# A change to a kernel

A Trainium2 kernel in Tile for eight cores. Each change is traced through the code before it is run; then its result is given, and at the end why.

## The inputs

From the reference program:

~~~python
kernel_name = 'mk_decoder_postln_d1_seqx_r8_79860c'
~~~

The reference program's inputs, by name, type and shape, before any split over the cores:

~~~text
x: bfloat16 [16, 56, 512]
ctx_4096: bfloat16 [16, 1500, 512]
L0_attn_norm_w: bfloat16 [512]
L0_attn_in_proj_w: bfloat16 [18560, 512]
L0_attn_conv_w: bfloat16 [10240, 4]
L0_attn_conv_b: bfloat16 [10240]
L0_attn_dt_bias: bfloat16 [128]
L0_attn_A_log: bfloat16 [128]
L0_attn_Dp: bfloat16 [128]
L0_attn_gnorm_w: bfloat16 [8192]
L0_attn_out_proj_w: bfloat16 [512, 8192]
L0_ffn_W_base: bfloat16 [512, 512]
L0_ffn_b_base: bfloat16 [512]
L0_ffn_W_router: bfloat16 [8, 512]
L0_ffn_lora_A: bfloat16 [8, 16, 512]
L0_ffn_lora_B: bfloat16 [8, 512, 16]
~~~

## The kernel

This version passes the check below. Parts that the changes do not touch are left out, as marked.

~~~python
from concourse import bass, mybir
from concourse.kernels.custom_comms.mesh import tile_mesh_alltoall_device
AF = mybir.ActivationFunctionType
OP = mybir.AluOpType
AX = mybir.AxisListType
ET = mybir.EngineType
bf = mybir.dt.bfloat16
f32 = mybir.dt.float32
GROUPS = [list(range(8))]
EPS = 1e-5
LNEXP = "natural_log_exp_and_others"
def input_shard_spec():
    return {}
def kernel(tc, ins, outs):
    nc = tc.nc
    V, A, G, T, SY = nc.vector, nc.scalar, nc.gpsimd, nc.tensor, nc.sync
    ins = {k: v[tuple(slice(None) for _ in v.shape)] for k, v in ins.items()}
    x = ins["x"]
    ctx = ins["ctx_4096"]
    W = ins["L0_attn_in_proj_w"]
    out = outs[0]
    with (
        tc.tile_pool(name="const", bufs=1) as cp,
        tc.tile_pool(name="work", bufs=2) as wp,
        tc.tile_pool(name="psum", bufs=8, space=bass.MemoryType.PSUM) as pp,
        tc.manual_schedule(engines={ET.PE, ET.Activation, ET.DVE, ET.Pool, ET.SP}),
    ):
        def ps(shape, dt=f32, name="ps"):
            return pp.tile(shape, dt, name=name, tag="ps")
        ones = cp.tile([128, 512], bf, name="ones")
        V.memset(ones[:], 1.0)
        ident = cp.tile([128, 128], bf, name="ident")
        G.memset(ident[:], 0.0)
        U = cp.tile([112, 112], bf, name="U")
        V.memset(U[:], 1.0)
        mCB = cp.tile([112, 112], bf, name="mCB")
        V.memset(mCB[:], 1.0)
        epsc = cp.tile([128, 1], f32, name="epsc")
        V.memset(epsc[:], EPS)
        one1 = cp.tile([1, 1], f32, name="one1")
        V.memset(one1[:], 1.0)
        nX = 6
        Xs = [cp.tile([128, 8, 60], bf, name=f"X{i}") for i in range(nX)]
# ... lines 44 to 46 left out
        def warm(n):
            for _ in range(n):
                T.matmul(junk[:], lhsT=ones[:, 0:128], rhs=ones[:], start=True, stop=True)
        warm(9)
        nw = cp.tile([128, 4], bf, name="nw")
        A.dma_start(out=nw[:], in_=ins["L0_attn_norm_w"].rearrange("(k p) -> p k", p=128))
        xT = [cp.tile([128, 4, 448], bf, name=f"xT{h}") for h in range(2)]
        xn = cp.tile([128, 4, 448], bf, name="xn")
        def load_xT(h):
            SY.dma_start_transpose(out=xT[h][:], in_=x[8 * h : 8 * h + 8].rearrange("b s d -> (b s) d"))
        load_xT(0)
        pid = nc.sync.partition_id()
        def loadT(name, row0, n):
            t = cp.tile([128, 4, n], bf, name=name)
            SY.dma_start_transpose(out=t[:], in_=W[bass.ds(row0, n), :])
            return t
        WB = loadT("WB", pid * 128 + 16384, 128)
        load_xT(1)
        Wdt = loadT("Wdt", pid * 16 + 18432, 16)
        WC = loadT("WC", pid * 128 + 17408, 128)
# ... lines 67 to 71 left out
        WoT = cp.tile([128, 8, 512], bf, name="WoT")
        SY.dma_start_transpose(out=WoT[:], in_=ins["L0_attn_out_proj_w"][:, bass.ds(pid * 1024, 1024)])
        KT = [cp.tile([128, 4, 1504], bf, name=f"KT{h}") for h in range(2)]
        KTt = [cp.tile([128, 4, 16], bf, name=f"KTt{h}") for h in range(2)]
        Mraw = cp.tile([128, 4 * 1792], bf, name="Mraw")
        M = [Mraw[0:112, q * 1792 : (q + 1) * 1792].rearrange("p (a i) -> p a i", a=16) for q in range(4)]
        VV0 = cp.tile([128, 2, 6, 512], bf, name="VV0")
        VV = [VV0[:], Mraw[:, 0:6144].rearrange("p (g c d) -> p g c d", g=2, c=6)]
        xo = cp.tile([128, 512], bf, name="xo")
        RA = cp.tile([128, 4, 144], bf, name="RA")
        WbT = cp.tile([128, 4, 512], bf, name="WbT")
        LB = cp.tile([128, 512], bf, name="LB")
# ... lines 84 to 87 left out
        SY.dma_start_transpose(out=RA[:, :, 0:128], in_=ins["L0_ffn_lora_A"].rearrange("e r d -> (e r) d"))
        SY.dma_start_transpose(out=WbT[:], in_=ins["L0_ffn_W_base"][:, :])
# ... lines 90 to 95 left out
        cw = cp.tile([128, 10, 4], bf, name="cw")
        cb = cp.tile([128, 10], bf, name="cb")
# ... lines 98 to 100 left out
        alog = cp.tile([112, 16], bf, name="alog")
        G.dma_start(out=alog[:], in_=ins["L0_attn_A_log"][bass.ds(pidg * 16, 16)].unsqueeze(0).to_broadcast([112, 16]))
        dtb = cp.tile([112, 16], bf, name="dtb")
        G.dma_start(out=dtb[:], in_=ins["L0_attn_dt_bias"][bass.ds(pidg * 16, 16)].unsqueeze(0).to_broadcast([112, 16]))
        G.dma_start(out=cw[:, 0:8, :], in_=cwd[bass.ds(pidg * 1024, 1024), :].rearrange("(k p) f -> p k f", p=128))
        diag = [cp.tile([128, 4, 128], bf, name=f"diag{j}") for j in range(10)]
        def mk_diag(eng, j):
            eng.tensor_tensor(
                out=diag[j][:],
                in0=ident[:].unsqueeze(1).to_broadcast([128, 4, 128]),
                in1=cw[:, j, :].unsqueeze(2).to_broadcast([128, 4, 128]),
                op=OP.mult,
            )
# ... lines 114 to 118 left out
        dpt = cp.tile([128, 8], bf, name="dpt")
        dps = ins["L0_attn_Dp"][bass.ds(pidg * 16, 16)].rearrange("(k two) -> two k", two=2)
        for i in range(2):
            G.dma_start(out=dpt[64 * i : 64 * i + 64, :], in_=dps[i : i + 1, :].to_broadcast([64, 8]))
        gw = cp.tile([128, 8], bf, name="gw")
        G.dma_start(out=gw[:], in_=ins["L0_attn_gnorm_w"][bass.ds(pidg * 1024, 1024)].rearrange("(k p) -> p k", p=128))
        nwf = cp.tile([128, 4], f32, name="nwf")
        cwf = cp.tile([128, 10, 4], f32, name="cwf")
        cbf = cp.tile([128, 10], f32, name="cbf")
        gwf = cp.tile([128, 8], f32, name="gwf")
        dpf = cp.tile([128, 8], f32, name="dpf")
        triX = cp.tile([112, 56, 16], bf, name="triX")
        ident2 = cp.tile([128, 128], bf, name="ident2")
        Aneg = cp.tile([112, 16], f32, name="Aneg")
        SI = cp.tile([128, 64], bf, name="SI")
        SIf = cp.tile([128, 64], f32, name="SIf")
        SW = cp.tile([128, 128], f32, name="SW")
        bb = cp.tile([1, 512], bf, name="bb")
        dt = [cp.tile([112, 4, 16], f32, name=f"dt{h}") for h in range(2)]
        rsb = [cp.tile([128, 448], f32, name=f"rsb{h}") for h in range(2)]
        L = cp.tile([112, 4, 16, 56], bf, name="L")
        send = cp.tile([128, 8, 4, 56], bf, name="send")
        recvs = [cp.tile([128, 8, 4, 56], bf, name=f"recv{h}") for h in range(2)]
        hT = xT
        s2 = cp.tile([128, 4, 448], bf, name="s2")
        am1 = [t[0:112, 2 * i : 2 * i + 2, :].rearrange("p a b -> p (a b)").rearrange("p (i a) -> p i a", a=16) for t in (xn, s2) for i in range(2)]
        def rms_scale(h):
            p = ps([128, 448])
            for d in range(4):
                T.matmul(p[:], lhsT=ones[:, 0:128], rhs=s2[:, d, :], start=d == 0, stop=d == 3)
            A.activation(out=rsb[h][:], in_=p[:], func=AF.Ln, scale=1.0 / 512, bias=epsc[:])
            A.activation(out=rsb[h][:], in_=rsb[h][:], func=AF.Exp, scale=-0.5)
        def dt_mm(src):
            p = ps([112, 4, 16])
            for q in range(4):
                for d in range(4):
                    T.matmul(p[:, q, :], lhsT=src[:, d, q * 112 : q * 112 + 112], rhs=Wdt[:, d, :], start=d == 0, stop=d == 3)
            return p
        def dts(h, p, rst=None):
            z = wp.tile([112, 4, 16], f32, name="z")
            if rst is not None:
                V.tensor_tensor(out=z[:], in0=p[:], in1=rst[:].unsqueeze(2).to_broadcast([112, 4, 16]), op=OP.mult)
                V.tensor_tensor(out=z[:], in0=z[:], in1=dtb[:].unsqueeze(1).to_broadcast([112, 4, 16]), op=OP.add)
            else:
                V.tensor_tensor(out=z[:], in0=p[:], in1=dtb[:].unsqueeze(1).to_broadcast([112, 4, 16]), op=OP.add)
            az = wp.tile([112, 4, 16], f32, name="az")
# ... lines 165 to 168 left out
            aa = wp.tile([112, 4, 16], bf, name="aa")
            V.tensor_tensor(out=aa[:], in0=dt[h][:], in1=Aneg[:].unsqueeze(1).to_broadcast([112, 4, 16]), op=OP.mult)
            return aa
        def seg(q, aa, eng, am=None):
            if am is None:
                am = wp.tile([112, 56, 16], bf, name="am")[:]
            eng.tensor_tensor(
                out=am,
                in0=aa[:, q, :].unsqueeze(1).to_broadcast([112, 56, 16]),
                in1=triX[:],
                op=OP.mult,
            )
            return am
        def seg_exp(q, am):
            for e in range(2):
                p = ps([112, 8, 56])
                T.matmul(p[:], lhsT=U[:], rhs=am.rearrange("p i a -> p a i")[:, e * 8 : e * 8 + 8, :], start=True, stop=True)
                A.activation(out=L[:, q, e * 8 : e * 8 + 8, :], in_=p[:], func=AF.Exp)
        st = {}
        xctr = [0]
        def wsel(kind):
            if kind == "B":
                return WB, 0, 8
            if kind == "C":
                return WC, 0, 9
            return Wh[kind // 2], (kind % 2) * 128, kind
        def proj(src, w, c0):
            p = ps([128, 448])
            for d in range(4):
                T.matmul(p[:], lhsT=w[:, d, c0 : c0 + 128], rhs=src[:, d, :], start=d == 0, stop=d == 3)
            return p
        def s_proj(it, raw=False):
            h, kind = it
            w, c0, j = wsel(kind)
            p = proj(xn if raw else hT[h], w, c0)
            X = Xs[xctr[0] % nX]
            xctr[0] += 1
            src = p[:].rearrange("p (b t) -> p b t", b=8)
            if raw:
                V.tensor_tensor(out=X[:, :, 4:60], in0=src, in1=rsb[0][:].rearrange("p (b t) -> p b t", b=8), op=OP.mult)
            else:
                A.copy(out=X[:, :, 4:60], in_=src)
            st[it] = {"X": X}
        def s_conv(it):
            h, kind = it
            _, _, j = wsel(kind)
            X = st[it]["X"]
            if it in DVE_CONV:
                acc = wp.tile([128, 8, 56], f32, name="acc")
# ... lines 218 to 227 left out
        def s_silu(it):
            h, kind = it
            j = wsel(kind)[2]
            hid = wp.tile([128, 448], bf, name="hid", bufs=7)
            A.activation(out=hid[:], in_=st[it].pop("pc"), func=AF.Silu, bias=cbf[:, j : j + 1])
            st[it]["hid"] = hid
        def s_gate(it):
            h, k = it
            pg = proj(hT[h], Wg[k // 2], (k % 2) * 128)
            sg = wp.tile([128, 448], bf, name="sg", bufs=6)
            A.activation(out=sg[:], in_=pg[:], func=AF.Silu)
            st[it]["sg"] = sg
        def s_tr(it):
            h, k = it
            hid = st[it]["hid"]
            pt = ps([112, 4, 128], bf)
            for q in range(4):
                T.transpose(pt[:, q, :], hid[:, q * 112 : q * 112 + 112], ident[:])
            hd = wp.tile([112, 4, 2, 64], bf, name="hd", bufs=5)
            V.tensor_tensor(
                out=hd[:],
                in0=pt[:].rearrange("p q (a b) -> p q a b", a=2),
                in1=dt[h][:, :, 2 * k : 2 * k + 2].unsqueeze(3).to_broadcast([112, 4, 2, 64]),
                op=OP.mult,
            )
            st[it]["hd"] = hd
        def s_Y(it, sq_eng=None):
            h, k = it
            s = st[it]
            py = ps([128, 448])
            for q in range(4):
                for e in range(2):
                    T.matmul(py[64 * e : 64 * e + 64, q * 112 : q * 112 + 112], lhsT=s["hd"][:, q, e, :], rhs=M[q][:, 2 * k + e, :], start=True, stop=True)
            y1 = wp.tile([128, 448], bf, name="y1")
            V.scalar_tensor_tensor(out=y1[:], in0=s["hid"][:], scalar=dpf[:, k : k + 1], in1=py[:], op0=OP.mult, op1=OP.add)
            yy = wp.tile([128, 448], bf, name="yy", bufs=11)
            V.tensor_tensor(out=yy[:], in0=y1[:], in1=s["sg"][:], op=OP.mult)
            sq = wp.tile([128, 448], bf, name="sq", bufs=3)
            (sq_eng or G).tensor_tensor(out=sq[:], in0=yy[:], in1=yy[:], op=OP.mult)
            s["yy"], s["sq"] = yy, sq
        pss = {}
        def s_ss(it):
            h, k = it
            if k == 0:
                pss[h] = ps([128, 448])
            T.matmul(pss[h][:], lhsT=ones[:, 0:128], rhs=st[it]["sq"][:], start=k == 0, stop=k == 7)
        def cbM(h):
            Bt, Ct = st[(h, "B")]["hid"], st[(h, "C")]["hid"]
            p = ps([112, 4, 112])
            cbm = wp.tile([112, 4, 112], bf, name="cbm", bufs=1)
            for q in range(4):
                T.matmul(p[:, q, :], lhsT=Bt[:, q * 112 : q * 112 + 112], rhs=Ct[:, q * 112 : q * 112 + 112], start=True, stop=True)
            V.tensor_tensor(out=cbm[:], in0=p[:], in1=mCB[:].unsqueeze(1).to_broadcast([112, 4, 112]), op=OP.mult)
            st[(h, "cbm")] = cbm
        def mkM(h, q, eng):
            cbm = st[(h, "cbm")]
            eng.tensor_tensor(
                out=M[q].rearrange("p a (b i) -> p a b i", b=2),
                in0=L[:, q].unsqueeze(2).to_broadcast([112, 16, 2, 56]),
                in1=cbm[:, q].rearrange("p (b i) -> p b i", b=2).unsqueeze(1).to_broadcast([112, 16, 2, 56]),
                op=OP.mult,
            )
        def gnorm(h):
            rs = rsb[h]
            A.activation(out=rs[:], in_=pss[h][:], func=AF.Ln, scale=1.0 / 1024, bias=epsc[:])
            A.activation(out=rs[:], in_=rs[:], func=AF.Exp, scale=-0.5)
            return rs
        def outp(h, po, oc, ks):
            for k in ks:
                T.matmul(po[:], lhsT=WoT[:, k, oc * 128 : oc * 128 + 128], rhs=st[(h, k)]["yy"][:], start=k == 0, stop=k == 7)
        def evac_out(h, po, oc, rs):
            V.tensor_tensor(
                out=send[:, :, oc, :],
                in0=po[:].rearrange("p (s t) -> p s t", s=8),
                in1=rs[:].rearrange("p (s t) -> p s t", s=8),
                op=OP.mult,
            )
        def a2a(h):
            tile_mesh_alltoall_device(
                tc,
                recvs[h][:].rearrange("p r o t -> p r (o t)"),
                send[:].rearrange("p r o t -> p r (o t)"),
                replica_groups=GROUPS,
            )
        x2b = cp.tile([128, 512], bf, name="x2b")
        x1 = cp.tile([128, 512], f32, name="x1")
        Pt = [cp.tile([128, 768], bf, name=f"P{h}") for h in range(2)]
        qTs = [cp.tile([128, 4, 64], bf, name=f"qT{h}") for h in range(2)]
        qlo = [cp.tile([128, 4, 64], bf, name=f"qlo{h}") for h in range(2)]
        jt = {}
        def ln_stats(src, n, lo=0):
            s6 = wp.tile([128, 6], f32, name="bst")
            V.bn_stats(out=s6[lo : lo + n], in_=src)
            mv = wp.tile([128, 2], f32, name="bmv")
            V.bn_aggr(out=mv[lo : lo + n], in_=s6[lo : lo + n])
            r = wp.tile([128, 1], f32, name="brs")
            A.activation(out=r[lo : lo + n], in_=mv[lo : lo + n, 1:2], func=AF.Ln, bias=epsc[lo : lo + n])
            A.activation(out=r[lo : lo + n], in_=r[lo : lo + n], func=AF.Exp, scale=-0.5)
            return mv, r
        def norm(dst, src, mv, r, n, lo=0):
            V.tensor_scalar(out=dst, in0=src, scalar1=mv[lo : lo + n, 0:1], scalar2=r[lo : lo + n], op0=OP.subtract, op1=OP.mult)
        def at_ln(h):
            r, lo = recvs[h], 64 * h
            z = ps([128, 4, 56])
            T.matmul(z[:], lhsT=ident[:], rhs=r[:, 0], start=True, stop=False)
            for d in range(4):
                T.matmul(z[:, d, :], lhsT=xo[lo : lo + 56, d * 128 : d * 128 + 128], rhs=ident2[lo : lo + 56, lo : lo + 56], start=False, stop=False, skip_group_check=True)
            for R in range(1, 8):
                T.matmul(z[:], lhsT=ident[:], rhs=r[:, R], start=False, stop=R == 7)
            zq = wp.tile([128, 4, 2, 56], bf, name="zq")
            V.tensor_copy(out=zq[:, :, 0, :], in_=z[:])
            A.activation(out=zq[:, :, 1, :], in_=z[:], func=AF.Square)
            p = ps([128, 2, 56])
            for d in range(4):
                T.matmul(p[:], lhsT=ones[:, 0:128], rhs=zq[:, d], start=d == 0, stop=d == 3)
            mean = wp.tile([128, 56], f32, name="mean")
            V.tensor_scalar(out=mean[:], in0=p[:, 0, :], scalar1=1.0 / 512, scalar2=None, op0=OP.mult)
            m2 = wp.tile([128, 56], f32, name="m2")
            V.tensor_tensor(out=m2[:], in0=mean[:], in1=mean[:], op=OP.mult)
            V.scalar_tensor_tensor(out=m2[:], in0=p[:, 1, :], scalar=1.0 / 512, in1=m2[:], op0=OP.mult, op1=OP.subtract)
            A.activation(out=m2[:], in_=m2[:], func=AF.Ln, bias=epsc[:])
            A.activation(out=m2[:], in_=m2[:], func=AF.Exp, scale=-0.5)
            dd = wp.tile([128, 4, 56], f32, name="dd")
            V.tensor_tensor(out=dd[:], in0=z[:], in1=mean[:].unsqueeze(1).to_broadcast([128, 4, 56]), op=OP.subtract)
            V.tensor_tensor(out=qTs[h][:, :, 0:56], in0=dd[:], in1=m2[:].unsqueeze(1).to_broadcast([128, 4, 56]), op=OP.mult)
            jt[h, "ln"] = dd, m2
        def at_x1(h):
            lo = 64 * h
            dd, m2 = jt[h, "ln"]
            G.tensor_tensor(out=dd[:], in0=dd[:], in1=m2[:].unsqueeze(1).to_broadcast([128, 4, 56]), op=OP.mult)
            G.tensor_tensor(out=qlo[h][:, :, 0:56], in0=dd[:], in1=qTs[h][:, :, 0:56], op=OP.subtract)
        def at_x1t(h):
            lo = 64 * h
            p = ps([128, 512])
            for d in range(4):
                for i, src in enumerate((qTs[h], qlo[h])):
                    T.matmul(p[lo : lo + 64, d * 128 : d * 128 + 128], lhsT=src[:, d, :], rhs=ident[:], start=i == 0, stop=i == 1)
            A.copy(out=x1[lo : lo + 64, :], in_=p[lo : lo + 64, :])
        CH = ((0, 384), (384, 750))
        def at_score(h):
            lo = 64 * h
            qT = qTs[h]
            S = [ps([128, b - a]) for a, b in CH]
            nmx = wp.tile([128, 2], f32, name="mx")
            for c, (a, b) in enumerate(CH):
                for d in range(4):
                    for g in range(2):
                        T.matmul(S[c][64 * g : 64 * g + 64, :], lhsT=qT[:, d, :], rhs=KT[h][:, d, g * 750 + a : g * 750 + b], start=d == 0, stop=d == 3)
                V.tensor_reduce(out=nmx[:, c : c + 1], in_=S[c][:], axis=AX.X, op=OP.max, negate=True)
            nm = wp.tile([128, 1], f32, name="nm")
            V.tensor_tensor(out=nm[:], in0=nmx[:, 0:1], in1=nmx[:, 1:2], op=OP.min)
            P = Pt[h]
            ss = wp.tile([128, 2], f32, name="ss")
            for c, (a, b) in enumerate(CH):
                A.activation(out=P[:, a:b], in_=S[c][:], func=AF.Exp, bias=nm[:], accum_out=ss[:, c : c + 1])
            pm = ps([128, 1])
            T.matmul(pm[:], lhsT=SW[:], rhs=nm[:], start=True, stop=True)
            mm = wp.tile([128, 1], f32, name="mm")
            V.scalar_tensor_tensor(out=mm[:], in0=pm[:], scalar=nm[:], in1=nm[:], op0=OP.min, op1=OP.subtract)
            f = wp.tile([128, 1], f32, name="f")
            A.activation(out=f[:], in_=mm[:], func=AF.Exp)
            jt[h] = (P, ss, f)
        def at_pv(h):
            P, ss, f = jt[h]
            lo = 64 * h
            PT = wp.tile([128, 6, 128], bf, name="PT")
            for i in range(2):
                pt = ps([128, 3, 128], bf)
                for c in range(3):
                    T.transpose(pt[:, c, :], P[:, (3 * i + c) * 128 : (3 * i + c) * 128 + 128], ident[:])
                V.tensor_copy(out=PT[:, 3 * i : 3 * i + 3], in_=pt[:])
            fs = wp.tile([128, 1], f32, name="fs")
            V.scalar_tensor_tensor(out=fs[:], in0=ss[:, 0:1], scalar=ss[:, 1:2], in1=f[:], op0=OP.add, op1=OP.mult)
            if "Z" not in jt:
                jt["Z"], jt["tot"] = ps([128, 512]), ps([128, 1])
            Z, tot = jt["Z"], jt["tot"]
            O = ps([128, 512])
            for c in range(6):
                for g in range(2):
                    T.matmul(O[64 * g : 64 * g + 64, :], lhsT=PT[:, c, 64 * g : 64 * g + 64], rhs=VV[h][:, g, c, :], start=c == 0, stop=c == 5)
                if c == 3:
                    T.matmul(tot[lo : lo + 64, :], lhsT=SIf[:], rhs=fs[:], start=True, stop=True)
            Oc = wp.tile([128, 512], bf, name="Oc")
            V.tensor_scalar(out=Oc[:, 0:256], in0=O[:, 0:256], scalar1=f[:], scalar2=None, op0=OP.mult)
            A.mul(out=Oc[:, 256:512], in_=O[:, 256:512], mul=f[:])
            T.matmul(Z[lo : lo + 64, 0:256], lhsT=SI[:], rhs=Oc[:, 0:256], start=True, stop=True)
            T.matmul(Z[lo : lo + 64, 256:512], lhsT=SI[:], rhs=Oc[:, 256:512], start=True, stop=True)
        def ffn():
            Z, tot = jt["Z"], jt["tot"]
            rS = wp.tile([128, 1], f32, name="rS")
            V.reciprocal(out=rS[:], in_=tot[:])
            z2 = wp.tile([128, 512], f32, name="z2", bufs=1)
            V.scalar_tensor_tensor(out=z2[:], in0=Z[:], scalar=rS[:], in1=x1[:], op0=OP.mult, op1=OP.add)
            mv, rr = ln_stats(z2[:], 128)
            norm(x2b[:], z2[:], mv, rr, 128)
            x2 = x1
            p = ps([128, 4, 128], bf)
            for d in range(4):
                T.transpose(p[:, d, :], x2b[:, d * 128 : d * 128 + 128], ident[:])
            xT2 = wp.tile([128, 4, 128], bf, name="x2T", bufs=1)
            V.tensor_copy(out=xT2[:], in_=p[:])
            norm(x2[:], z2[:], mv, rr, 128)
            H = ps([128, 136])
            for d in range(4):
                T.matmul(H[:], lhsT=xT2[:, d, :], rhs=RA[:, d, 0:136], start=d == 0, stop=d == 3)
            F = ps([128, 512])
            T.matmul(F[:], lhsT=ones[0:1, 0:128], rhs=bb[:], start=True, stop=False)
            for d in range(4):
                T.matmul(F[:], lhsT=xT2[:, d, :], rhs=WbT[:, d, :], start=False, stop=False)
            m8 = wp.tile([128, 8], f32, name="m8")
            V.max(out=m8[:], in_=H[:, 128:136])
            n1 = wp.tile([128, 1], f32, name="n1")
            V.tensor_scalar(out=n1[:], in0=m8[:, 0:1], scalar1=-1.0, scalar2=None, op0=OP.mult)
            e = wp.tile([128, 8], f32, name="e")
            A.activation(out=e[:], in_=H[:, 128:136], func=AF.Exp, bias=n1[:])
            we = wp.tile([128, 8], f32, name="we")
            den = wp.tile([128, 1], f32, name="den")
            V.scalar_tensor_tensor(out=we[:], in0=H[:, 128:136], scalar=m8[:, 1:2], in1=e[:], op0=OP.is_ge, op1=OP.mult, accum_out=den[:])
            V.reciprocal(out=den[:], in_=den[:])
            V.tensor_scalar(out=we[:], in0=we[:], scalar1=den[:], scalar2=2.0, op0=OP.mult, op1=OP.mult)
            hw = wp.tile([128, 8, 16], bf, name="hw")
            V.tensor_tensor(out=hw[:], in0=H[:, 0:128].rearrange("p (e r) -> p e r", e=8), in1=we[:].unsqueeze(2).to_broadcast([128, 8, 16]), op=OP.mult)
            pw = ps([128, 128], bf)
            T.transpose(pw[:], hw[:].rearrange("p e r -> p (e r)"), ident[:])
            hwT = wp.tile([128, 128], bf, name="hwT")
            V.tensor_copy(out=hwT[:], in_=pw[:])
            T.matmul(F[:], lhsT=hwT[:], rhs=LB[:], start=False, stop=True)
            z3 = z2
            V.tensor_tensor(out=z3[:], in0=F[:], in1=x2[:], op=OP.add)
            mv, rr = ln_stats(z3[:], 128)
            fin = wp.tile([128, 2, 256], bf, name="fin", bufs=1)
            ev = VV0[:].rearrange("p g c d -> p (g c d)")
            every = [ev[:, j * 2048 : j * 2048 + 2048].rearrange("p (r c) -> p r c", r=8) for j in range(2)]
            with tc.collective(replica_groups=GROUPS, shared_outs=every, sems=2) as cc:
                for j in range(2):
                    norm(fin[:, j], z3[:, j * 256 : j * 256 + 256], mv, rr, 128)
                    cc.remote_dma_broadcast_einops(every[j], fin[:, j], remote_sem=cc.sems[j], repeat="R p c -> S p R c")
                for j in range(2):
                    cc.wait_inc(cc.sems[j], 16, acquire=[every[j]])
            for j in range(2):
                for h in range(2):
                    (SY if h == 0 else A).dma_start(out=out[8 * h : 8 * h + 8, :, j * 256 : j * 256 + 256].rearrange("r s d -> s r d"), in_=every[j][64 * h : 64 * h + 56])
        def late_loads():
            for h in range(2):
                G.tensor_copy(out=KT[h][:, :, 1488:1500], in_=KTt[h][:, :, 4:16])
        def load_v(h, eng, p):
            G.memset(VV[h][96:128, :, 5, :], 0.0)
            srcg = ctx[bass.ds(p + 8 * h, 1)].rearrange("o s d -> (o s) d")
            for g in range(2):
                s = srcg[750 * g : 750 * g + 640, :]
                eng.dma_start(out=VV[h][:, g, 0:5, :], in_=s.rearrange("(c p) d -> p c d", p=128))
                eng.dma_start(out=VV[h][0:110, g, 5, :], in_=srcg[750 * g + 640 : 750 * g + 750, :])
        def load_xo(h):
            SY.dma_start(out=xo[64 * h : 64 * h + 56, :], in_=x[bass.ds(pid + 8 * h, 1)].rearrange("o s d -> (o s) d"))
        wr = cp.tile([8, 512], bf, name="wr")
        lbn = cp.tile([128, 4, 8, 16], bf, name="lbn")
        def load_ffn():
            SY.dma_start(out=wr[:], in_=ins["L0_ffn_W_router"][:, :])
            for oc in range(4):
                SY.dma_start(out=lbn[:, oc], in_=ins["L0_ffn_lora_B"][:, oc * 128 : oc * 128 + 128, :].rearrange("e p r -> p e r"))
            SY.dma_start(out=bb[:], in_=ins["L0_ffn_b_base"].unsqueeze(0))
        def ffn_weights():
            p = ps([128, 4, 8], bf)
            for d in range(4):
                T.transpose(p[:, d, :], wr[:, d * 128 : d * 128 + 128], ident[0:8, 0:8])
            V.tensor_copy(out=RA[:, :, 128:136], in_=p[:])
            p = ps([128, 512], bf)
            for oc in range(4):
                T.transpose(p[:, oc * 128 : oc * 128 + 128], lbn[:, oc].rearrange("p e r -> p (e r)"), ident[:])
            V.tensor_copy(out=LB[:], in_=p[:])
            V.tensor_tensor(out=SI[:], in0=ident[:, 0:64], in1=ident[:, 64:128], op=OP.add)
            V.tensor_tensor(out=ident2[:], in0=ident[:], in1=ident[:], op=OP.add)
            V.tensor_copy(out=SIf[:], in_=SI[:])
            V.tensor_copy(out=SW[:, 0:64], in_=ident[:, 64:128])
            V.tensor_copy(out=SW[:, 64:128], in_=ident[:, 0:64])
        DVE_CONV = {(0, 4), (1, "B"), (0, 6), (1, 1), (1, 3), (1, 5)}
        A.preload_act_table_set(LNEXP)
        V.tensor_copy(out=nwf[:], in_=nw[:])
        tri = wp.tile([112, 56], bf, name="tri", bufs=1)
        V.tensor_tensor(out=tri[:], in0=mCB[:, 0:56], in1=mCB[:, 56:112], op=OP.add)
        V.tensor_copy(out=triX[:], in_=tri[:].unsqueeze(2).to_broadcast([112, 56, 16]))
        xsc = lambda dst, h, d: V.tensor_scalar(out=dst[:, d, :], in0=xT[h][:, d, :], scalar1=nwf[:, d : d + 1], scalar2=None, op0=OP.mult)
        A.activation(out=s2[:, 0:2], in_=xT[0][:, 0:2], func=AF.Square)
        V.tensor_tensor(out=s2[:, 2:4], in0=xT[0][:, 2:4], in1=xT[0][:, 2:4], op=OP.mult)
        for d in range(4):
            xsc(xn, 0, d)
        def rs_tok(h):
            pr = ps([112, 4])
            for q in range(4):
                T.matmul(pr[:, q : q + 1], lhsT=rsb[h][0:1, q * 112 : q * 112 + 112], rhs=one1[:], start=True, stop=True)
            rst = wp.tile([112, 4], f32, name="rst")
            V.tensor_copy(out=rst[:], in_=pr[:])
            return rst
        warm(1)
        rms_scale(0)
        A.activation(out=Aneg[:], in_=alog[:], func=AF.Exp)
        s_proj((0, "B"), True)
        V.tensor_scalar(out=Aneg[:], in0=Aneg[:], scalar1=-1.0, scalar2=None, op0=OP.mult)
        A.activation(out=s2[:], in_=xT[1][:], func=AF.Square)
# ... lines 527 to 548 left out
        V.tensor_copy(out=cbf[:], in_=cb[:])
# ... lines 550 to 558 left out
        for q in range(4):
            seg(q, aa1, G, am1[q])
        load_v(0, SY, pid)
        load_xo(0)
        load_xo(1)
# ... lines 564 to 566 left out
        V.tensor_copy(out=cwf[:], in_=cw[:])
        V.tensor_copy(out=dpf[:], in_=dpt[:])
        seq = [(0, k) for k in range(6)] + [(1, "B"), (1, "C"), (0, 6), (0, 7)] + [(1, k) for k in range(8)]
        n = len(seq)
        at = lambda i: seq[i] if 0 <= i < n else None
        isk = lambda i: 0 <= i < n and isinstance(seq[i][1], int)
        ysched = {i + 3: [i] for i in range(n)}
        pos = {}
        i01 = seq.index((0, 7))
        i10 = seq.index((1, 0))
        for i in range(1, n + 6):
            if i == 2:
                for d in range(4):
                    V.scalar_tensor_tensor(out=hT[1][:, d, :], in0=xT[1][:, d, :], scalar=nwf[:, d : d + 1], in1=rsb[1][:], op0=OP.mult, op1=OP.mult)
            if i == 3:
                V.tensor_copy(out=gwf[:], in_=gw[:])
                for k in range(8):
                    V.tensor_scalar(out=WoT[:, k, :], in0=WoT[:, k, :], scalar1=gwf[:, k : k + 1], scalar2=None, op0=OP.mult)
            if i == i01 + 4:
                ffn_weights()
# ... lines 587 to 589 left out
            if i == i01 + 2:
                A.preload_act_table_set(LNEXP)
                s_tr((0, 7))
                for q in range(2):
                    seg_exp(q, am1[q])
# ... lines 595 to 598 left out
                for q in range(4):
                    mkM(1, q, V)
                s_ss((0, 4))
                s_ss((0, 5))
                s_proj(seq[i])
                s_conv(seq[i - 1])
                for oc in range(4):
                    pos[oc] = ps([128, 448])
                    outp(0, pos[oc], oc, range(7))
                    if oc == 0:
                        s_ss((0, 6))
                        s_ss((0, 7))
                        rs0 = gnorm(0)
                s_silu(seq[i - 1])
                s_gate(seq[i - 1])
                for oc in range(4):
                    outp(0, pos[oc], oc, [7])
                    evac_out(0, pos[oc], oc, rs0)
                a2a(0)
                continue
            if at(i):
                s_proj(seq[i])
# ... lines 621 to 628 left out
            if isk(i - 2) and i != i01 + 2:
                s_tr(seq[i - 2])
            if isk(i - 1):
                s_gate(seq[i - 1])
            if at(i - 1) in DVE_CONV:
                s_silu(seq[i - 1])
            for y in ysched.get(i, []):
                if isk(y) and y != i01:
                    s_Y(seq[y], V if seq[y][1] == 7 else None)
            if isk(i - 5) and (seq[i - 5][0] == 1 or seq[i - 5][1] < 4):
                s_ss(seq[i - 5])
            if i == n + 2:
                load_v(1, SY, pid)
                for oc in range(4):
                    pos[oc] = ps([128, 448])
                    outp(1, pos[oc], oc, range(7))
        A.preload_act_table_set(LNEXP)
        rs1 = gnorm(1)
        for oc in range(4):
            outp(1, pos[oc], oc, [7])
            evac_out(1, pos[oc], oc, rs1)
        a2a(1)
        at_ln(0)
        at_x1(0)
        at_score(0)
        at_x1t(0)
        at_pv(0)
        at_ln(1)
        at_x1(1)
        at_score(1)
        at_x1t(1)
        at_pv(1)
        ffn()
~~~

## The check

Each version is built for the chip and then run in the instruction-level simulator with its race detector on. The run must end, and the outputs must be finite and agree with the reference within bounds. A version can fail by a data race, a semaphore race, a deadlock, NaN or inf, wrong values, a read of memory that it has not written, or a refusal by the build. The simulator fills memory that was never written with NaN and refuses most reads of bytes that still belong to an earlier tile. Tile gives a tile its slot at its first write; tiles of one tag take their slots in the order in which the code first writes them, while other ready work may be reordered; a deadlock over slots is found when the kernel is built.

## Change 1, to the kernel above

~~~diff
--- before.py
+++ after.py
@@ -1,5 +1,4 @@
 from concourse import bass, mybir
-from concourse.kernels.custom_comms.mesh import tile_mesh_alltoall_device
 AF = mybir.ActivationFunctionType
 OP = mybir.AluOpType
 AX = mybir.AxisListType
@@ -137,8 +136,8 @@
         dt = [cp.tile([112, 4, 16], f32, name=f"dt{h}") for h in range(2)]
         rsb = [cp.tile([128, 448], f32, name=f"rsb{h}") for h in range(2)]
         L = cp.tile([112, 4, 16, 56], bf, name="L")
-        send = cp.tile([128, 8, 4, 56], bf, name="send")
-        recvs = [cp.tile([128, 8, 4, 56], bf, name=f"recv{h}") for h in range(2)]
+        send = [cp.tile([128, 8, 2, 56], bf, name=f"send{j}") for j in range(2)]
+        recvs = [[cp.tile([128, 8, 2, 56], bf, name=f"recv{h}{j}") for j in range(2)] for h in range(2)]
         hT = xT
         s2 = cp.tile([128, 4, 448], bf, name="s2")
         am1 = [t[0:112, 2 * i : 2 * i + 2, :].rearrange("p a b -> p (a b)").rearrange("p (i a) -> p i a", a=16) for t in (xn, s2) for i in range(2)]
@@ -295,62 +294,63 @@
         def outp(h, po, oc, ks):
             for k in ks:
                 T.matmul(po[:], lhsT=WoT[:, k, oc * 128 : oc * 128 + 128], rhs=st[(h, k)]["yy"][:], start=k == 0, stop=k == 7)
-        def evac_out(h, po, oc, rs):
-            V.tensor_tensor(
-                out=send[:, :, oc, :],
+        def evac_out(h, po, oc, rs, eng):
+            eng.tensor_tensor(
+                out=send[oc // 2][:, :, oc % 2, :],
                 in0=po[:].rearrange("p (s t) -> p s t", s=8),
                 in1=rs[:].rearrange("p (s t) -> p s t", s=8),
                 op=OP.mult,
             )
-        def a2a(h):
-            tile_mesh_alltoall_device(
-                tc,
-                recvs[h][:].rearrange("p r o t -> p r (o t)"),
-                send[:].rearrange("p r o t -> p r (o t)"),
-                replica_groups=GROUPS,
-            )
+        def out_a2a(h, pos, rs, engs):
+            flat = lambda t: t[:].rearrange("p r o t -> p r (o t)")
+            with tc.collective(replica_groups=GROUPS, shared_outs=[flat(t) for t in recvs[h]], sems=2) as cc:
+                for oc in range(4):
+                    outp(h, pos[oc], oc, [7])
+                    evac_out(h, pos[oc], oc, rs, engs[oc])
+                    if oc % 2:
+                        j = oc // 2
+                        cc.remote_dma_broadcast_einops(flat(recvs[h][j]), flat(send[j]), remote_sem=cc.sems[j], rearrange="R P S F -> S P R F")
+                for j in range(2):
+                    cc.wait_inc(cc.sems[j], 16, acquire=[flat(recvs[h][j])])
         x2b = cp.tile([128, 512], bf, name="x2b")
         x1 = cp.tile([128, 512], f32, name="x1")
         Pt = [cp.tile([128, 768], bf, name=f"P{h}") for h in range(2)]
         qTs = [cp.tile([128, 4, 64], bf, name=f"qT{h}") for h in range(2)]
         qlo = [cp.tile([128, 4, 64], bf, name=f"qlo{h}") for h in range(2)]
         jt = {}
-        def ln_stats(src, n, lo=0):
-            s6 = wp.tile([128, 6], f32, name="bst")
-            V.bn_stats(out=s6[lo : lo + n], in_=src)
-            mv = wp.tile([128, 2], f32, name="bmv")
-            V.bn_aggr(out=mv[lo : lo + n], in_=s6[lo : lo + n])
-            r = wp.tile([128, 1], f32, name="brs")
-            A.activation(out=r[lo : lo + n], in_=mv[lo : lo + n, 1:2], func=AF.Ln, bias=epsc[lo : lo + n])
-            A.activation(out=r[lo : lo + n], in_=r[lo : lo + n], func=AF.Exp, scale=-0.5)
-            return mv, r
         def norm(dst, src, mv, r, n, lo=0):
             V.tensor_scalar(out=dst, in0=src, scalar1=mv[lo : lo + n, 0:1], scalar2=r[lo : lo + n], op0=OP.subtract, op1=OP.mult)
-        def at_ln(h):
-            r, lo = recvs[h], 64 * h
+        def at_ln_a(h):
+            lo = 64 * h
             z = ps([128, 4, 56])
-            T.matmul(z[:], lhsT=ident[:], rhs=r[:, 0], start=True, stop=False)
-            for d in range(4):
-                T.matmul(z[:, d, :], lhsT=xo[lo : lo + 56, d * 128 : d * 128 + 128], rhs=ident2[lo : lo + 56, lo : lo + 56], start=False, stop=False, skip_group_check=True)
-            for R in range(1, 8):
-                T.matmul(z[:], lhsT=ident[:], rhs=r[:, R], start=False, stop=R == 7)
-            zq = wp.tile([128, 4, 2, 56], bf, name="zq")
-            V.tensor_copy(out=zq[:, :, 0, :], in_=z[:])
-            A.activation(out=zq[:, :, 1, :], in_=z[:], func=AF.Square)
+            zb = wp.tile([128, 4, 56], bf, name="zb", bufs=1)
+            zs = wp.tile([128, 4, 56], bf, name="zs", bufs=1)
+            for j in range(2):
+                r = recvs[h][j]
+                for R in range(8):
+                    T.matmul(z[:, 2 * j : 2 * j + 2, :], lhsT=ident[:], rhs=r[:, R], start=R == 0, stop=R == 7)
+                    if R == 0:
+                        for d in (2 * j, 2 * j + 1):
+                            T.matmul(z[:, d, :], lhsT=xo[lo : lo + 56, d * 128 : d * 128 + 128], rhs=ident2[lo : lo + 56, lo : lo + 56], start=False, stop=False, skip_group_check=True)
+            V.tensor_copy(out=zb[:], in_=z[:])
+            V.tensor_tensor(out=zs[:], in0=zb[:], in1=zb[:], op=OP.mult)
             p = ps([128, 2, 56])
-            for d in range(4):
-                T.matmul(p[:], lhsT=ones[:, 0:128], rhs=zq[:, d], start=d == 0, stop=d == 3)
+            for i, src in enumerate((zb, zs)):
+                for d in range(4):
+                    T.matmul(p[:, i, :], lhsT=ones[:, 0:128], rhs=src[:, d], start=d == 0, stop=d == 3)
             mean = wp.tile([128, 56], f32, name="mean")
             V.tensor_scalar(out=mean[:], in0=p[:, 0, :], scalar1=1.0 / 512, scalar2=None, op0=OP.mult)
             m2 = wp.tile([128, 56], f32, name="m2")
             V.tensor_tensor(out=m2[:], in0=mean[:], in1=mean[:], op=OP.mult)
             V.scalar_tensor_tensor(out=m2[:], in0=p[:, 1, :], scalar=1.0 / 512, in1=m2[:], op0=OP.mult, op1=OP.subtract)
+            dd = wp.tile([128, 4, 56], f32, name="dd")
+            V.tensor_tensor(out=dd[:], in0=z[:], in1=mean[:].unsqueeze(1).to_broadcast([128, 4, 56]), op=OP.subtract)
+            jt[h, "ln"] = dd, m2
+        def at_ln_b(h):
+            dd, m2 = jt[h, "ln"]
             A.activation(out=m2[:], in_=m2[:], func=AF.Ln, bias=epsc[:])
             A.activation(out=m2[:], in_=m2[:], func=AF.Exp, scale=-0.5)
-            dd = wp.tile([128, 4, 56], f32, name="dd")
-            V.tensor_tensor(out=dd[:], in0=z[:], in1=mean[:].unsqueeze(1).to_broadcast([128, 4, 56]), op=OP.subtract)
             V.tensor_tensor(out=qTs[h][:, :, 0:56], in0=dd[:], in1=m2[:].unsqueeze(1).to_broadcast([128, 4, 56]), op=OP.mult)
-            jt[h, "ln"] = dd, m2
         def at_x1(h):
             lo = 64 * h
             dd, m2 = jt[h, "ln"]
@@ -363,16 +363,19 @@
                 for i, src in enumerate((qTs[h], qlo[h])):
                     T.matmul(p[lo : lo + 64, d * 128 : d * 128 + 128], lhsT=src[:, d, :], rhs=ident[:], start=i == 0, stop=i == 1)
             A.copy(out=x1[lo : lo + 64, :], in_=p[lo : lo + 64, :])
-        CH = ((0, 384), (384, 750))
-        def at_score(h):
-            lo = 64 * h
+        CH = ((0, 512), (512, 750))
+        def at_score_mm(h):
             qT = qTs[h]
             S = [ps([128, b - a]) for a, b in CH]
-            nmx = wp.tile([128, 2], f32, name="mx")
             for c, (a, b) in enumerate(CH):
                 for d in range(4):
                     for g in range(2):
                         T.matmul(S[c][64 * g : 64 * g + 64, :], lhsT=qT[:, d, :], rhs=KT[h][:, d, g * 750 + a : g * 750 + b], start=d == 0, stop=d == 3)
+            jt[h, "S"] = S
+        def at_softmax(h):
+            S = jt[h, "S"]
+            nmx = wp.tile([128, 2], f32, name="mx")
+            for c in range(2):
                 V.tensor_reduce(out=nmx[:, c : c + 1], in_=S[c][:], axis=AX.X, op=OP.max, negate=True)
             nm = wp.tile([128, 1], f32, name="nm")
             V.tensor_tensor(out=nm[:], in0=nmx[:, 0:1], in1=nmx[:, 1:2], op=OP.min)
@@ -380,6 +383,9 @@
             ss = wp.tile([128, 2], f32, name="ss")
             for c, (a, b) in enumerate(CH):
                 A.activation(out=P[:, a:b], in_=S[c][:], func=AF.Exp, bias=nm[:], accum_out=ss[:, c : c + 1])
+            jt[h] = (P, ss, nm)
+        def at_f(h):
+            P, ss, nm = jt[h]
             pm = ps([128, 1])
             T.matmul(pm[:], lhsT=SW[:], rhs=nm[:], start=True, stop=True)
             mm = wp.tile([128, 1], f32, name="mm")
@@ -391,49 +397,63 @@
             P, ss, f = jt[h]
             lo = 64 * h
             PT = wp.tile([128, 6, 128], bf, name="PT")
-            for i in range(2):
-                pt = ps([128, 3, 128], bf)
-                for c in range(3):
-                    T.transpose(pt[:, c, :], P[:, (3 * i + c) * 128 : (3 * i + c) * 128 + 128], ident[:])
-                V.tensor_copy(out=PT[:, 3 * i : 3 * i + 3], in_=pt[:])
+            for a, b in ((0, 4), (4, 6)):
+                pt = ps([128, b - a, 128], bf)
+                for c in range(a, b):
+                    T.transpose(pt[:, c - a, :], P[:, c * 128 : c * 128 + 128], ident[:])
+                V.tensor_copy(out=PT[:, a:b], in_=pt[:])
             fs = wp.tile([128, 1], f32, name="fs")
             V.scalar_tensor_tensor(out=fs[:], in0=ss[:, 0:1], scalar=ss[:, 1:2], in1=f[:], op0=OP.add, op1=OP.mult)
             if "Z" not in jt:
-                jt["Z"], jt["tot"] = ps([128, 512]), ps([128, 1])
+                jt["Z"], jt["tot"] = [ps([128, 256]) for _ in range(2)], ps([128, 1])
             Z, tot = jt["Z"], jt["tot"]
-            O = ps([128, 512])
-            for c in range(6):
-                for g in range(2):
-                    T.matmul(O[64 * g : 64 * g + 64, :], lhsT=PT[:, c, 64 * g : 64 * g + 64], rhs=VV[h][:, g, c, :], start=c == 0, stop=c == 5)
-                if c == 3:
+            Oc = [wp.tile([128, 256], bf, name=f"Oc{j}") for j in range(2)]
+            for j in range(2):
+                O = ps([128, 256])
+                for c in range(6):
+                    for g in range(2):
+                        T.matmul(O[64 * g : 64 * g + 64, :], lhsT=PT[:, c, 64 * g : 64 * g + 64], rhs=VV[h][:, g, c, j * 256 : j * 256 + 256], start=c == 0, stop=c == 5)
+                if j == 0:
+                    A.mul(out=Oc[j][:], in_=O[:], mul=f[:])
                     T.matmul(tot[lo : lo + 64, :], lhsT=SIf[:], rhs=fs[:], start=True, stop=True)
-            Oc = wp.tile([128, 512], bf, name="Oc")
-            V.tensor_scalar(out=Oc[:, 0:256], in0=O[:, 0:256], scalar1=f[:], scalar2=None, op0=OP.mult)
-            A.mul(out=Oc[:, 256:512], in_=O[:, 256:512], mul=f[:])
-            T.matmul(Z[lo : lo + 64, 0:256], lhsT=SI[:], rhs=Oc[:, 0:256], start=True, stop=True)
-            T.matmul(Z[lo : lo + 64, 256:512], lhsT=SI[:], rhs=Oc[:, 256:512], start=True, stop=True)
+                else:
+                    V.tensor_scalar(out=Oc[j][:], in0=O[:], scalar1=f[:], scalar2=None, op0=OP.mult)
+            for j in range(2):
+                T.matmul(Z[j][lo : lo + 64, :], lhsT=SI[:], rhs=Oc[j][:], start=True, stop=True)
+        def rstd(mv):
+            r = wp.tile([128, 1], f32, name="brs")
+            A.activation(out=r[:], in_=mv[:, 1:2], func=AF.Ln, bias=epsc[:])
+            A.activation(out=r[:], in_=r[:], func=AF.Exp, scale=-0.5)
+            return r
         def ffn():
             Z, tot = jt["Z"], jt["tot"]
+            H2 = [slice(0, 256), slice(256, 512)]
             rS = wp.tile([128, 1], f32, name="rS")
             V.reciprocal(out=rS[:], in_=tot[:])
             z2 = wp.tile([128, 512], f32, name="z2", bufs=1)
-            V.scalar_tensor_tensor(out=z2[:], in0=Z[:], scalar=rS[:], in1=x1[:], op0=OP.mult, op1=OP.add)
-            mv, rr = ln_stats(z2[:], 128)
-            norm(x2b[:], z2[:], mv, rr, 128)
+            s6 = wp.tile([128, 2, 6], f32, name="bst")
+            mv = wp.tile([128, 2], f32, name="bmv")
+            for j in range(2):
+                V.scalar_tensor_tensor(out=z2[:, H2[j]], in0=Z[j][:], scalar=rS[:], in1=x1[:, H2[j]], op0=OP.mult, op1=OP.add)
+                V.bn_stats(out=s6[:, j], in_=z2[:, H2[j]])
+            V.bn_aggr(out=mv[:], in_=s6[:])
+            rr = rstd(mv)
+            xT2 = [wp.tile([128, 2, 128], bf, name=f"x2T{j}", bufs=1) for j in range(2)]
+            for j in range(2):
+                norm(x2b[:, H2[j]], z2[:, H2[j]], mv, rr, 128)
+                p = ps([128, 2, 128], bf)
+                for d in range(2):
+                    T.transpose(p[:, d, :], x2b[:, (2 * j + d) * 128 : (2 * j + d) * 128 + 128], ident[:])
+                (A.copy if j == 0 else V.tensor_copy)(out=xT2[j][:], in_=p[:])
             x2 = x1
-            p = ps([128, 4, 128], bf)
-            for d in range(4):
-                T.transpose(p[:, d, :], x2b[:, d * 128 : d * 128 + 128], ident[:])
-            xT2 = wp.tile([128, 4, 128], bf, name="x2T", bufs=1)
-            V.tensor_copy(out=xT2[:], in_=p[:])
             norm(x2[:], z2[:], mv, rr, 128)
             H = ps([128, 136])
             for d in range(4):
-                T.matmul(H[:], lhsT=xT2[:, d, :], rhs=RA[:, d, 0:136], start=d == 0, stop=d == 3)
+                T.matmul(H[:], lhsT=xT2[d // 2][:, d % 2, :], rhs=RA[:, d, 0:136], start=d == 0, stop=d == 3)
             F = ps([128, 512])
             T.matmul(F[:], lhsT=ones[0:1, 0:128], rhs=bb[:], start=True, stop=False)
             for d in range(4):
-                T.matmul(F[:], lhsT=xT2[:, d, :], rhs=WbT[:, d, :], start=False, stop=False)
+                T.matmul(F[:], lhsT=xT2[d // 2][:, d % 2, :], rhs=WbT[:, d, :], start=False, stop=d == 3)
             m8 = wp.tile([128, 8], f32, name="m8")
             V.max(out=m8[:], in_=H[:, 128:136])
             n1 = wp.tile([128, 1], f32, name="n1")
@@ -443,24 +463,31 @@
             we = wp.tile([128, 8], f32, name="we")
             den = wp.tile([128, 1], f32, name="den")
             V.scalar_tensor_tensor(out=we[:], in0=H[:, 128:136], scalar=m8[:, 1:2], in1=e[:], op0=OP.is_ge, op1=OP.mult, accum_out=den[:])
-            V.reciprocal(out=den[:], in_=den[:])
-            V.tensor_scalar(out=we[:], in0=we[:], scalar1=den[:], scalar2=2.0, op0=OP.mult, op1=OP.mult)
             hw = wp.tile([128, 8, 16], bf, name="hw")
             V.tensor_tensor(out=hw[:], in0=H[:, 0:128].rearrange("p (e r) -> p e r", e=8), in1=we[:].unsqueeze(2).to_broadcast([128, 8, 16]), op=OP.mult)
+            V.reciprocal(out=den[:], in_=den[:])
             pw = ps([128, 128], bf)
             T.transpose(pw[:], hw[:].rearrange("p e r -> p (e r)"), ident[:])
             hwT = wp.tile([128, 128], bf, name="hwT")
-            V.tensor_copy(out=hwT[:], in_=pw[:])
-            T.matmul(F[:], lhsT=hwT[:], rhs=LB[:], start=False, stop=True)
+            A.copy(out=hwT[:], in_=pw[:])
+            V.tensor_tensor(out=x2[:], in0=F[:], in1=x2[:], op=OP.add)
             z3 = z2
-            V.tensor_tensor(out=z3[:], in0=F[:], in1=x2[:], op=OP.add)
-            mv, rr = ln_stats(z3[:], 128)
+            FL = [ps([128, 256]) for _ in range(2)]
+            s6 = wp.tile([128, 2, 6], f32, name="bst")
+            mv = wp.tile([128, 2], f32, name="bmv")
+            for j in range(2):
+                T.matmul(FL[j][:], lhsT=hwT[:], rhs=LB[:, H2[j]], start=True, stop=True)
+            for j in range(2):
+                V.scalar_tensor_tensor(out=z3[:, H2[j]], in0=FL[j][:], scalar=den[:], in1=x2[:, H2[j]], op0=OP.mult, op1=OP.add)
+                V.bn_stats(out=s6[:, j], in_=z3[:, H2[j]])
+            V.bn_aggr(out=mv[:], in_=s6[:])
+            rr = rstd(mv)
             fin = wp.tile([128, 2, 256], bf, name="fin", bufs=1)
             ev = VV0[:].rearrange("p g c d -> p (g c d)")
             every = [ev[:, j * 2048 : j * 2048 + 2048].rearrange("p (r c) -> p r c", r=8) for j in range(2)]
             with tc.collective(replica_groups=GROUPS, shared_outs=every, sems=2) as cc:
                 for j in range(2):
-                    norm(fin[:, j], z3[:, j * 256 : j * 256 + 256], mv, rr, 128)
+                    norm(fin[:, j], z3[:, H2[j]], mv, rr, 128)
                     cc.remote_dma_broadcast_einops(every[j], fin[:, j], remote_sem=cc.sems[j], repeat="R p c -> S p R c")
                 for j in range(2):
                     cc.wait_inc(cc.sems[j], 16, acquire=[every[j]])
@@ -494,7 +521,7 @@
             p = ps([128, 512], bf)
             for oc in range(4):
                 T.transpose(p[:, oc * 128 : oc * 128 + 128], lbn[:, oc].rearrange("p e r -> p (e r)"), ident[:])
-            V.tensor_copy(out=LB[:], in_=p[:])
+            V.tensor_scalar(out=LB[:], in0=p[:], scalar1=2.0, scalar2=None, op0=OP.mult)
             V.tensor_tensor(out=SI[:], in0=ident[:, 0:64], in1=ident[:, 64:128], op=OP.add)
             V.tensor_tensor(out=ident2[:], in0=ident[:], in1=ident[:], op=OP.add)
             V.tensor_copy(out=SIf[:], in_=SI[:])
@@ -574,7 +601,7 @@
         pos = {}
         i01 = seq.index((0, 7))
         i10 = seq.index((1, 0))
-        for i in range(1, n + 6):
+        for i in range(1, n + 1):
             if i == 2:
                 for d in range(4):
                     V.scalar_tensor_tensor(out=hT[1][:, d, :], in0=xT[1][:, d, :], scalar=nwf[:, d : d + 1], in1=rsb[1][:], op0=OP.mult, op1=OP.mult)
@@ -611,10 +638,7 @@
                         rs0 = gnorm(0)
                 s_silu(seq[i - 1])
                 s_gate(seq[i - 1])
-                for oc in range(4):
-                    outp(0, pos[oc], oc, [7])
-                    evac_out(0, pos[oc], oc, rs0)
-                a2a(0)
+                out_a2a(0, pos, rs0, [V] * 4)
                 continue
             if at(i):
                 s_proj(seq[i])
@@ -637,25 +661,36 @@
                     s_Y(seq[y], V if seq[y][1] == 7 else None)
             if isk(i - 5) and (seq[i - 5][0] == 1 or seq[i - 5][1] < 4):
                 s_ss(seq[i - 5])
-            if i == n + 2:
-                load_v(1, SY, pid)
-                for oc in range(4):
-                    pos[oc] = ps([128, 448])
-                    outp(1, pos[oc], oc, range(7))
+            if i == n - 2:
+                at_ln_a(0)
+                at_x1(0)
         A.preload_act_table_set(LNEXP)
-        rs1 = gnorm(1)
+        at_ln_b(0)
+        s_tr((1, 7))
+        s_Y((1, 6))
+        s_ss((1, 4))
+        at_score_mm(0)
+        s_Y((1, 7), V)
+        load_v(1, SY, pid)
+        s_ss((1, 5))
+        s_ss((1, 6))
         for oc in range(4):
-            outp(1, pos[oc], oc, [7])
-            evac_out(1, pos[oc], oc, rs1)
-        a2a(1)
-        at_ln(0)
-        at_x1(0)
-        at_score(0)
+            pos[oc] = ps([128, 448])
+            outp(1, pos[oc], oc, range(7))
+            if oc == 1:
+                s_ss((1, 7))
+                rs1 = gnorm(1)
+        at_softmax(0)
+        out_a2a(1, pos, rs1, [V] * 4)
         at_x1t(0)
+        at_f(0)
         at_pv(0)
-        at_ln(1)
+        at_ln_a(1)
+        at_ln_b(1)
         at_x1(1)
-        at_score(1)
+        at_score_mm(1)
+        at_softmax(1)
+        at_f(1)
         at_x1t(1)
         at_pv(1)
         ffn()
~~~

### Trace

1. The diff, hunk by hunk.
 - The import of the mesh all-to-all goes away.
 - `send` and `recvs[h]` are split into halves of [128, 8, 2, 56].
 - `evac_out` gains `eng`. `out_a2a` replaces `a2a`: one collective with two sems, two broadcasts and two waits.
 - `ln_stats` is removed. `at_ln` becomes `at_ln_a` (sums, mean, variance, `dd`) and `at_ln_b` (Ln, Exp, `qTs`).
 - `CH` becomes (0,512),(512,750). `at_score` becomes `at_score_mm`, `at_softmax`, `at_f`.
 - `at_pv`: transposes grouped 4+2; `Z`, `O`, `Oc` in halves of 256.
 - `ffn`: halved statistics, `F` closed early, `FL` added, normalisation by `den` moved after the LoRA matmul, the factor 2 moved into `LB`.
 - The main loop ends at `n` instead of `n + 5`; at `i == n - 2` it calls `at_ln_a(0)` and `at_x1(0)`; the tail is rewritten.

2. Split buffers. A half is 8·2·56·2 = 1792 bytes a partition, so two halves equal the old 3584. With oc = 0..3, `send[oc // 2][:, :, oc % 2, :]` gives (0,0), (0,1), (1,0), (1,1). The input `po` has 448 = 8·56 columns. Every half is filled before its broadcast at oc = 1 and oc = 3. `V` reads one tensor from PSUM (`po`) and one from SBUF (`rs`), which is legal.

3. Is `send` overwritten by the second exchange while the first still reads it? Two `wait_inc(cc.sems[j], 16, acquire=...)` close each collective, one sem per half, on arrival of the receives. The printed text does not show how the collective tracks its source read. Tile tracks tile accesses and writes the waits. Nothing printed demonstrates a hole there, so this stays a small residue.

4. `at_ln_a`, PSUM. `z` is 224 fp32 columns = 896 bytes, one bank. j = 0, R = 0: `start=True` overwrites columns of d = 0, 1 and sets their bits; xo matmuls for d = 0, 1 add; R = 1..7 add. j = 1, R = 0: `start=True` clears the whole bank's bits, but the Trainium skill states that only bits go and data remain. Group 0 has already finished, so its sums survive. The same holds for `p[:, 0, :]` followed by `p[:, 1, :]`: the groups are sequential, not interleaved. Both close.

5. Loop shortening, n = 18. `seq` is: 0..5 = (0,0..5), 6 = (1,B), 7 = (1,C), 8 = (0,6), 9 = (0,7), 10..17 = (1,0..7). i01 = 9, so the exchange of half 0 is at i = 11. Last trip i = 18: `s_tr(seq[16])` = (1,6); `s_gate(seq[17])` = (1,7); ysched gives y = 15 = (1,5); `s_ss(seq[13])` = (1,3). Left over are s_tr (1,7), s_Y (1,6) and (1,7), s_ss (1,4) to (1,7). The tail calls every one, in an order with each `sq` made first. Lines 621 to 628 are left out; they hold the convolution calls. The drop of trips closes.

6. PSUM slots in the tail: `pss[1]` 1, `S` 2, `pos` 4, makes 7; `py` for (1,7) is the eighth, freed by `y1` on `V` before the last of `pos` is needed. The `z` bank is freed after `dd`, at i = 16. `S[0]` is 512 fp32 = 2048 bytes, exactly one bank. No cycle appears: `at_softmax(0)` frees `S` and evac_out frees `pos`.

7. Now the hoisted call. At i = 16:
 `at_ln_a(0)` ends with `jt[h, "ln"] = dd, m2`, where `m2` was last written by `V.scalar_tensor_tensor(out=m2[:], ... op1=OP.subtract)`. It holds the variance; the Ln and Exp that turn it into the reciprocal deviation are in `at_ln_b`.
 `at_x1(0)` then runs
 `G.tensor_tensor(out=dd[:], in0=dd[:], in1=m2[:]...)` and
 `G.tensor_tensor(out=qlo[h][:, :, 0:56], in0=dd[:], in1=qTs[h][:, :, 0:56], op=OP.subtract)`.
 Who writes `qTs[0][:, :, 0:56]` before this? The only printed writer is `V.tensor_tensor(out=qTs[h][:, :, 0:56], ...)` in `at_ln_b`, and `at_ln_b(0)` comes after the loop, following `A.preload_act_table_set(LNEXP)`. It is therefore later in the code by trips 17 and 18.

8. Can scheduling rescue it? Tile derives its dependencies from the traced access order. The read on `G` is traced first, so the later write on `V` waits for the read; it is not turned into its producer. `manual_schedule` names all five engines as well. The read sees bytes no printed line has written.

9. Could a left-out line write them? `qT[:, d, :]` is used with all 64 columns, so columns 56:64 of `qTs` and `qlo` must be cleared in some unseen line. That need covers the pads; nothing printed needs 0:56 cleared, since the passing `at_ln` writes them before `at_x1`. If the unseen clearing spans the whole tile, the read gives zeros.

10. What follows in that case? `dd` was overwritten by (z − mean)·var. `at_ln_b(0)` then forms `qTs` = (z − mean)·var·rstd, which is (z − mean)·sqrt(var), and `qlo` holds (z − mean)·var − 0. `at_x1t` sums both into `x1`. The correct value is (z − mean)·rstd. The query is off by a factor of var and the residual by more. Values would be finite and wrong, so no branch leads to a correct result.

11. Remaining places, briefly. Half 1 calls `at_ln_a(1)`, `at_ln_b(1)`, `at_x1(1)` in the right order. `at_f(0)` sets `jt[0]` to (P, ss, f) before `at_pv(0)`. In `ffn`, `hw` uses unnormalised `we`, then `FL` is scaled by 1/`den`, and `LB` carries the 2.0: algebra holds. `x2` += F happens before z3 reuses `z2`, after `norm(x2...)` read it. `F` ends with `stop=d == 3`. PSUM inputs per V instruction are one each.

12. Weighing. The certain fault is `at_x1(0)` placed ahead of `at_ln_b(0)`. It is met first as the Pool read of `qTs[0][:, :, 0:56]`, unwritten in all printed lines, which the simulator fills with NaN. Wrong values are the fallback if an unseen full clear exists. The forecast is a read of never-written memory.

Verdict before the run: it reads memory that it has not written, or goes out of bounds (chance of passing: 2 in 100).

### Result

The version read memory that it had not written, or went out of bounds.

~~~text
concourse.bass_interp.WorkerFailure: Worker process crashed during simulation: 1 (exit code 1), 2 (exit code 1), 3 (exit code 1), 4 (exit code 1), 5 (exit code 1), 6 (exit code 1), 7 (exit code 1), 8 (exit code 1)
Worker 1 raised RuntimeError: Attempt to read data for sbuf tensor qT0_254 (id: 88) accessed memory that's uninitialized
(The other workers' errors are in this exception's `raised`, and on stderr.)
~~~

## Trying a fix

Step 7 of the trace found this fault. The message's `qT0_254` is `qTs[0]`, read uninitialized in worker 1 by the Pool subtract of the hoisted `at_x1(0)`. The repair must place that call after `at_ln_b(0)`, which supplies both `qTs[0]` and the finished `m2`; half 1 already has this order.

~~~diff
--- before.py
+++ after.py
@@ -664,7 +664,7 @@
             if i == n - 2:
                 at_ln_a(0)
-                at_x1(0)
         A.preload_act_table_set(LNEXP)
         at_ln_b(0)
+        at_x1(0)
         s_tr((1, 7))
         s_Y((1, 6))
~~~

After the move, Pool multiplies `dd` by the reciprocal deviation and subtracts a written `qTs[0]`; `dd` also reaches `at_ln_b(0)` unscaled. The move takes no PSUM slot, and `dd` and `m2` have two buffers each, with half 1 still later. What remains is a fault hidden behind the crash, in the split exchange, the rewritten tail or the halved statistics of `ffn`. Their slot counts and algebra hold on the printed lines, so passing is likely. Chance of passing: 80 in 100.

The patched version passed the check.

The pass confirms the order: `at_x1(0)` needs `at_ln_b(0)` before it. This cures the fault, since both `qTs[0]` and the final `m2` now precede their reads; the patched version was not run on a chip. It gives up only the early Pool work at `i == n - 2`; `at_ln_a(0)` stays hoisted. The patch is one hunk that moves one call, and no other place had to be mended to pass the check.

## Why change 1 failed

The deciding rule is that a producer must stand before its first read in the traced order; it comes from the kernel's call order, borne out by the run. Before the change the whole of `at_ln(0)` preceded `at_x1(0)`, which protected the read and the in-place scaling of `dd`. A chip would be harmed (not run): by the code alone, `qlo` would be made from leftover bytes and `qTs` from a wrongly scaled `dd`.

The trace in hindsight. The forecast was right, by the real cause: steps 7 and 8 decide the case and hold.

One false step. Step 3: "Two `wait_inc(cc.sems[j], 16, acquire=...)` close each collective". By default `wait_inc` executes nothing; it declares the count, and this core's later accesses of the `recvs[h][j]` halves wait for it. The 16 is right: eight senders adding 2 each.

Recounted and correct: n = 18, i01 = 9, trip 16 for the early call, 1792 bytes a half, 2048 bytes for `S[0]`.

Step 5 left the unprinted loop lines open; the patched version's pass shows that the shortened loop meets the check. The branch of steps 9 and 10, an unseen full clear giving finite wrong values, was a guess; the failing run settles that 0:56 had no such clear before the read.

To carry over. When a function is split in two and a caller of its results moves between the halves, list each tile and each in-place value the caller reads, and check which half writes it in its final form.
